# A change to a kernel

A Trainium2 kernel in Tile for eight cores. Each change is traced through the code before it is run; then its result is given, and at the end why.

## The inputs

From the reference program:

~~~python
kernel_name = 'mk_seq_preln_d2_jaxref_r8_7c1e3d'
~~~

The reference program's inputs, by name, type and shape, before any split over the cores:

~~~text
L0_attn_x: bfloat16 [8, 512, 256]
L0_attn_Wq: bfloat16 [256, 256]
L0_attn_Wk: bfloat16 [256, 64]
L0_attn_Wv: bfloat16 [256, 64]
L0_attn_Wo: bfloat16 [256, 256]
L0_ffn_router_w: bfloat16 [32, 256]
L0_ffn_w_gate: bfloat16 [32, 256, 96]
L0_ffn_w_up: bfloat16 [32, 256, 96]
L0_ffn_w_down: bfloat16 [32, 96, 256]
L1_attn_w_qkv: bfloat16 [256, 768]
L1_attn_b_qkv: bfloat16 [768]
L1_attn_w_out: bfloat16 [256, 256]
L1_attn_b_out: bfloat16 [256]
L1_ffn_gate_w: bfloat16 [16, 256]
L1_ffn_w1: bfloat16 [16, 176, 256]
L1_ffn_w2: bfloat16 [16, 256, 176]
L1_ffn_w3: bfloat16 [16, 176, 256]
L1_ffn_sw1: bfloat16 [352, 256]
L1_ffn_sw2: bfloat16 [256, 352]
L1_ffn_sw3: bfloat16 [352, 256]
~~~

## The kernel

This version passes the check below.

~~~python
import numpy as np
import ml_dtypes
import concourse.bass as bass
import concourse.tile as tile
from concourse import mybir
F32 = mybir.dt.float32
BF = mybir.dt.bfloat16
U32 = mybir.dt.uint32
ALU = mybir.AluOpType
AF = mybir.ActivationFunctionType
AX = mybir.AxisListType
PSUM = bass.MemoryType.PSUM
EPS = 1e-5
def input_shard_spec():
    return {"L0_attn_x": (("core_a", "core_b", "hbm"), None, None)}
def _tables():
    t = np.arange(512, dtype=np.float64)[:, None]
    inv = 1.0 / 10000.0 ** (np.arange(8, dtype=np.float64) / 8)
    ang = t * inv
    cos = np.concatenate([np.cos(ang), np.cos(ang)], 1)
    sin = np.concatenate([-np.sin(ang), np.sin(ang)], 1)
    tab = np.stack([cos, sin], 1).reshape(4, 128, 32).transpose(1, 0, 2).reshape(128, 128)
    iota = np.tile(np.arange(16), (128, 1))
    f = np.concatenate([tab, iota, np.full((128, 1), -0.5)], 1).astype(np.float32)
    b = np.eye(128).astype(ml_dtypes.bfloat16)
    return f, b
class K:
    def __init__(self, tc, ins, outs):
        self.tc, self.nc, self.ins, self.outs = tc, tc.nc, ins, outs
    def load(self, P):
        nc, ins = self.nc, self.ins
        f, b = _tables()
        fd = nc.inline_tensor(f, name="ftab")
        bd = nc.inline_tensor(b, name="btab")
        D = nc.sync.dma_start
        x0 = P.tile([128, 4, 256], BF, name="x0")
        xs = ins["L0_attn_x"][0].rearrange("(t p) d -> p t d", p=128)
        D(out=x0[:, 0:2, :], in_=xs[:, 0:2])
        ft = P.tile([128, 145], F32, name="ft")
        D(out=ft[:], in_=fd[:])
        idn = P.tile([128, 128], BF, name="idn")
        D(out=idn[:], in_=bd[:])
        wqkv0 = P.tile([128, 2, 384], BF, name="wqkv0")
        kt = lambda a: a.rearrange("(k p) n -> p k n", p=128)
        D(out=wqkv0[:, :, 0:256], in_=kt(ins["L0_attn_Wq"][:]))
        D(out=wqkv0[:, :, 256:320], in_=kt(ins["L0_attn_Wk"][:]))
        D(out=wqkv0[:, :, 320:384], in_=kt(ins["L0_attn_Wv"][:]))
        D(out=x0[:, 2:4, :], in_=xs[:, 2:4])
        wo0 = P.tile([128, 2, 256], BF, name="wo0")
        D(out=wo0[:], in_=kt(ins["L0_attn_Wo"][:]))
        rw = P.tile([32, 256], BF, name="rw")
        D(out=rw[:], in_=ins["L0_ffn_router_w"][:])
        gw = P.tile([16, 256], BF, name="gw")
        D(out=gw[:], in_=ins["L1_ffn_gate_w"][:])
        wg = P.tile([128, 2, 32, 96], BF, name="wg")
        wu = P.tile([128, 2, 32, 96], BF, name="wu")
        wd = P.tile([128, 2, 12, 256], BF, name="wd")
        wdd = ins["L0_ffn_w_down"][:].rearrange("e i d -> (e i) d").rearrange("(g p t) d -> p g t d", g=2, p=128)
        for g in range(2):
            es = slice(g * 16, g * 16 + 16)
            for w, nm in ((wg, "L0_ffn_w_gate"), (wu, "L0_ffn_w_up")):
                for k in range(2):
                    D(out=w[:, k, es, :], in_=ins[nm][es].rearrange("e (k p) i -> p k e i", p=128)[:, k])
            D(out=wd[:, g], in_=wdd[:, g])
        wqkv1 = P.tile([128, 2, 768], BF, name="wqkv1")
        D(out=wqkv1[:], in_=kt(ins["L1_attn_w_qkv"][:]))
        wo1 = P.tile([128, 2, 256], BF, name="wo1")
        D(out=wo1[:], in_=kt(ins["L1_attn_w_out"][:]))
        bias1 = P.tile([1, 1024], BF, name="bias1")
        D(out=bias1[:, 0:768], in_=ins["L1_attn_b_qkv"][:].unsqueeze(0))
        D(out=bias1[:, 768:1024], in_=ins["L1_attn_b_out"][:].unsqueeze(0))
        w1n, w3n = (P.tile([128, 2, 2816], BF, name=n) for n in ("w1t", "w3t"))
        w2n = P.tile([128, 2, 16, 176], BF, name="w2n")
        s1n, s3n = (P.tile([128, 2, 352], BF, name=n) for n in ("s1t", "s3t"))
        s2n = P.tile([128, 2, 352], BF, name="s2n")
        w1d, w3d = (ins[n][:].rearrange("e i d -> (e i) d") for n in ("L1_ffn_w1", "L1_ffn_w3"))
        for k in range(2):
            ks = slice(k * 128, k * 128 + 128)
            nc.sync.dma_start_transpose(out=w1n[:, k, :], in_=w1d[:, ks])
            nc.sync.dma_start_transpose(out=w3n[:, k, :], in_=w3d[:, ks])
            nc.sync.dma_start_transpose(out=s1n[:, k, :], in_=ins["L1_ffn_sw1"][:, ks])
            nc.sync.dma_start_transpose(out=s3n[:, k, :], in_=ins["L1_ffn_sw3"][:, ks])
        for k in range(2):
            ks = slice(k * 128, k * 128 + 128)
            D(out=w2n[:, k], in_=ins["L1_ffn_w2"][:, ks, :].rearrange("e p i -> p e i"))
            D(out=s2n[:, k, :], in_=ins["L1_ffn_sw2"][ks, :])
        self.__dict__.update({k: v for k, v in locals().items() if k not in ("self", "nc", "ins")})
        ones = P.tile([1, 128], BF, name="ones")
        nc.vector.memset(ones[:], 1.0)
        self.ones = ones
        self.kpad = [P.tile([128, 512], BF, name=f"kpad{i}") for i in range(4)]
        for t in self.kpad:
            nc.gpsimd.memset(t[:], 0.0)
        self.va = [P.tile([128, 4, 4, 17], BF, name="va0"), P.tile([128, 4, 16, 17], BF, name="va1")]
        for t in self.va:
            nc.gpsimd.memset(t[:, :, :, 16:17], 1.0)
        self.QT = P.tile([128, 2, 512], BF, name="QT")
        self.KT = P.tile([128, 4, 512], BF, name="KT")
        self.rl = P.tile([128, 2, 2, 2, 16], F32, name="rl")
        self.rwT = P.tile([128, 2, 32], BF, name="rwT")
        self.gwT = P.tile([128, 2, 16], BF, name="gwT")
        self.w2t = P.tile([128, 22, 256], BF, name="w2t")
        self.s2t = P.tile([128, 3, 256], BF, name="s2t")
    def mt(self, shape, dtype=F32):
        return self.pm.tile(shape, dtype, name="m", tag="m")
    def prep(self):
        nc = self.nc
        m = self.mt([128, 2, 64], BF)
        for k in range(2):
            nc.tensor.transpose(m[:, k, 0:32], self.rw[:, k * 128 : k * 128 + 128], self.idn[:32, :32])
            nc.tensor.transpose(m[:, k, 32:48], self.gw[:, k * 128 : k * 128 + 128], self.idn[:16, :16])
        nc.vector.tensor_copy(self.rwT[:], m[:, :, 0:32])
        nc.vector.tensor_copy(self.gwT[:], m[:, :, 32:48])
    def prep_w2(self, n, n_of):
        nc = self.nc
        w2f = self.w2n[:].rearrange("p k e i -> p k (e i)")
        ts = list(range(22))[n * 22 // n_of : (n + 1) * 22 // n_of]
        for a in range(0, len(ts), 4):
            tt = ts[a : a + 4]
            m = self.mt([128, 4, 256], BF)
            for j, t in enumerate(tt):
                for k in range(2):
                    nc.tensor.transpose(m[:, j, k * 128 : k * 128 + 128], w2f[:, k, t : t + 127 * 22 + 1 : 22], self.idn[:])
            nc.vector.tensor_copy(self.w2t[:, tt[0] : tt[0] + len(tt), :], m[:, : len(tt), :])
        if n == n_of - 1:
            m = self.mt([128, 3, 256], BF)
            for j, c in enumerate((128, 128, 96)):
                for k in range(2):
                    nc.tensor.transpose(m[:c, j, k * 128 : k * 128 + 128], self.s2n[:, k, j * 128 : j * 128 + c], self.idn[:])
            nc.vector.tensor_copy(self.s2t[:, 0:2, :], m[:, 0:2, :])
            nc.vector.tensor_copy(self.s2t[:96, 2, :], m[:96, 2, :])
    def lnT(self, src, dst):
        nc, W = self.nc, self.W
        st = W.tile([128, 6], F32, name="st")
        nc.vector.bn_stats(st[:], src)
        mv = W.tile([128, 2], F32, name="mv")
        nc.vector.bn_aggr(mv[:], st[:])
        ve = W.tile([128, 1], F32, name="ve")
        nc.vector.tensor_scalar(ve[:], mv[:, 1:2], EPS, None, op0=ALU.add)
        rs = W.tile([128, 1], F32, name="rs")
        nc.gpsimd.tensor_tensor(rs[:], ve[:], self.ft[:, 144:145], op=ALU.pow)
        xn = W.tile([128, 256], BF, name="xn")
        nc.vector.tensor_scalar(xn[:], src, mv[:, 0:1], rs[:], op0=ALU.subtract, op1=ALU.mult)
        m = self.mt([128, 2, 128], BF)
        for k in range(2):
            nc.tensor.transpose(m[:, k, :], xn[:, k * 128 : k * 128 + 128], self.idn[:])
        nc.scalar.copy(dst, m[:])
    def proj(self, l, i):
        nc, W = self.nc, self.W
        ts = slice(i * 128, i * 128 + 128)
        xT = W.tile([128, 2, 128], BF, name="xT")
        self.lnT(self.x0[:, i, :] if l == 0 else self.xr[i][:], xT[:])
        qb = W.tile([128, 256], BF, name="qb")
        kp = self.kpad[i]
        kpo = kp[:].rearrange("p (v g c) -> p v g c", v=2, g=8)
        if l == 0:
            m = self.mt([128, 384])
            for k in range(2):
                nc.tensor.matmul(m[:], xT[:, k, :], self.wqkv0[:, k, :], start=(k == 0), stop=(k == 1))
            nc.scalar.copy(self.va[0][:, i, :, 0:16], m[:, 320:384].rearrange("p (h d) -> p h d", d=16))
            cs = self.ft[:, i * 32 : i * 32 + 32].rearrange("p (a j d) -> p a j d", a=2, j=2)
            v = m[:, 0:320].rearrange("p (h j d) -> p h j d", j=2, d=8)
            bc = lambda a: cs[:, a].unsqueeze(1).to_broadcast([128, 20, 2, 8])
            t1 = W.tile([128, 20, 2, 8], F32, name="t1")
            t2 = W.tile([128, 20, 2, 8], F32, name="t2")
            nc.vector.tensor_tensor(t1[:], v, bc(0), op=ALU.mult)
            nc.vector.tensor_tensor(t2[:], v[:, :, ::-1, :], bc(1), op=ALU.mult)
            f1 = t1[:].rearrange("p h j d -> p (h j d)")
            f2 = t2[:].rearrange("p h j d -> p (h j d)")
            nc.vector.tensor_tensor(qb[:], f1[:, 0:256], f2[:, 0:256], op=ALU.add)
            kk = lambda f: f[:, 256:320].rearrange("p (h d) -> p h d", d=16).unsqueeze(2).to_broadcast([128, 4, 2, 16])
            for vv in range(2):
                o = kpo[:, vv].rearrange("p (h u) c -> p h u c", u=2)[:, :, :, vv * 16 : vv * 16 + 16]
                nc.gpsimd.tensor_tensor(o, kk(f1), kk(f2), op=ALU.add)
        else:
            m = self.mt([128, 512])
            for k in range(2):
                nc.tensor.matmul(m[:], xT[:, k, :], self.wqkv1[:, k, 0:512], start=(k == 0), stop=False)
            nc.tensor.matmul(m[:], self.ones[:], self.bias1[:, 0:512], start=False, stop=True)
            nc.scalar.copy(qb[:], m[:, 0:256])
            ki = m[:, 256:512].rearrange("p (g v d) -> p v g d", v=2, d=16)
            for vv in range(2):
                nc.vector.tensor_copy(kpo[:, vv, :, vv * 16 : vv * 16 + 16], ki[:, vv])
            m = self.mt([128, 256])
            for k in range(2):
                nc.tensor.matmul(m[:], xT[:, k, :], self.wqkv1[:, k, 512:768], start=(k == 0), stop=False)
            nc.tensor.matmul(m[:], self.ones[:], self.bias1[:, 512:768], start=False, stop=True)
            nc.scalar.copy(self.va[1][:, i, :, 0:16], m[:].rearrange("p (h d) -> p h d", d=16))
        m = self.mt([128, 6, 128], BF)
        for a in range(2):
            nc.tensor.transpose(m[:, a, :], qb[:, a * 128 : a * 128 + 128], self.idn[:])
        for a in range(4):
            nc.tensor.transpose(m[:, 2 + a, :], kp[:, a * 128 : a * 128 + 128], self.idn[:])
        nc.vector.tensor_copy(self.QT[:, :, ts], m[:, 0:2, :])
        nc.vector.tensor_copy(self.KT[:, :, ts], m[:, 2:6, :])
    def attn(self, l, half):
        nc, W = self.nc, self.W
        qt = [0, 1] if half == 0 else [2, 3]
        q0 = qt[0] * 128
        ysb = [W.tile([128, 256], BF, name=f"ysb{a}") for a in range(2)]
        for T in range(2):
            o = self.po.tile([128, 2, 8, 17], F32, name="o")
            for hl in range(8):
                r, v = hl // 2, hl % 2
                rs = slice(32 * r, 32 * r + 32)
                kv = (2 * T + r // 2) if l == 0 else 8 * T + hl
                pts = []
                for st in range(half + 1):
                    s = self.ps.tile([128, 512], F32, name="s")
                    diag = st == half
                    n = 384 if diag else 512
                    for jj in range(2):
                        j = 2 * st + jj
                        if diag and jj == 1:
                            os, qs = slice(256, 384), slice(q0 + 128, q0 + 256)
                        else:
                            os, qs = slice(jj * 256, jj * 256 + 256), slice(q0, q0 + 256)
                        nc.tensor.matmul(s[:, os], self.KT[rs, 2 * v + T, j * 128 : j * 128 + 128], self.QT[rs, T, qs], start=True, stop=True)
                    p = W.tile([128, 512], BF, name="pT", bufs=6)
                    nc.scalar.activation(p[:, :n], s[:, :n], AF.Exp, scale=0.25)
                    if diag:
                        pd = p[:].rearrange("p (a b) -> p a b", a=2)[:, :, 0:128]
                        nc.gpsimd.affine_select(out=pd, in_=pd, pattern=[[0, 2], [1, 128]], compare_op=ALU.is_ge, fill=0.0, base=0, channel_multiplier=-1)
                    pts.append(p)
                for a in range(2):
                    q = qt[a]
                    for j in range(q + 1):
                        c = (j % 2) * 256 + (a * 128 if not (j == 2 * half + 1) else 0)
                        nc.tensor.matmul(o[:, a, hl, :], pts[j // 2][:, c : c + 128], self.va[l][:, j, kv, :], start=(j == 0), stop=(j == q))
            rl = self.rl[:, l, half, T, :].rearrange("p (a h) -> p a h", a=2)
            nc.vector.reciprocal(rl, o[:, :, :, 16])
            for a in range(2):
                nc.vector.tensor_tensor(
                    ysb[a][:, T * 128 : T * 128 + 128].rearrange("p (h d) -> p h d", d=16),
                    o[:, a, :, 0:16], rl[:, a, :].unsqueeze(2).to_broadcast([128, 8, 16]), op=ALU.mult)
        for a in range(2):
            i = qt[a]
            m = self.mt([128, 2, 128], BF)
            for k in range(2):
                nc.tensor.transpose(m[:, k, :], ysb[a][:, k * 128 : k * 128 + 128], self.idn[:])
            yT = W.tile([128, 2, 128], BF, name="yT")
            nc.scalar.copy(yT[:], m[:])
            m = self.mt([128, 256])
            wo = self.wo0 if l == 0 else self.wo1
            for k in range(2):
                nc.tensor.matmul(m[:], yT[:, k, :], wo[:, k, :], start=(k == 0), stop=(k == 1 and l == 0))
            if l == 1:
                nc.tensor.matmul(m[:], self.ones[:], self.bias1[:, 768:1024], start=False, stop=True)
            xn = self.X.tile([128, 256], F32, name=f"xr{i}", bufs=4)
            nc.vector.tensor_tensor(xn[:], m[:], self.x0[:, i, :] if l == 0 else self.xr[i][:], op=ALU.add)
            self.xr[i] = xn
    def route(self, l, xT):
        nc, W = self.nc, self.W
        E = 32 if l == 0 else 16
        rT = self.rwT if l == 0 else self.gwT
        m = self.mt([128, E])
        for k in range(2):
            nc.tensor.matmul(m[:], xT[:, k, :], rT[:, k, :], start=(k == 0), stop=(k == 1))
        lg = W.tile([128, E], F32, name="lg")
        nc.vector.tensor_copy(lg[:], m[:])
        m8 = W.tile([128, 8], F32, name="m8")
        nc.vector.max(m8[:], lg[:])
        nm = W.tile([128, 1], F32, name="nm")
        nc.vector.tensor_scalar(nm[:], m8[:, 0:1], -1.0, None, op0=ALU.mult)
        ex = W.tile([128, E], F32, name="ex")
        sm = W.tile([128, 2], F32, name="sm")
        we = W.tile([128, E], F32, name="we")
        if l == 0:
            nc.scalar.activation(ex[:], lg[:], AF.Exp, bias=nm[:])
            mr = W.tile([128, E], F32, name="mr")
            nc.vector.match_replace(out=mr[:], in_to_replace=m8[:], in_values=lg[:], imm_value=-3e38)
            nc.vector.scalar_tensor_tensor(we[:], mr[:], -2e38, ex[:], op0=ALU.is_le, op1=ALU.mult, accum_out=sm[:, 0:1])
        else:
            nc.scalar.activation(ex[:], lg[:], AF.Exp, bias=nm[:], accum_out=sm[:, 0:1])
            ix = W.tile([128, 8], U32, name="ix")
            nc.vector.max_index(ix[:], m8[:], lg[:])
            ixf = W.tile([128, 2], F32, name="ixf")
            nc.vector.tensor_copy(ixf[:], ix[:, 0:2])
            mk = W.tile([128, E], F32, name="mk")
            nc.vector.tensor_scalar(mk[:], self.ft[:, 128:144], ixf[:, 0:1], None, op0=ALU.is_equal)
            nc.vector.scalar_tensor_tensor(mk[:], self.ft[:, 128:144], ixf[:, 1:2], mk[:], op0=ALU.is_equal, op1=ALU.add)
            nc.vector.tensor_tensor(we[:], ex[:], mk[:], op=ALU.mult)
        nc.vector.reciprocal(sm[:, 1:2], sm[:, 0:1])
        G = 2 if l == 0 else 1
        R = 8
        we2 = W.tile([128, 2, 16, 8], BF, name="we2")
        src = we[:].rearrange("p (g e) -> p g e", g=G).unsqueeze(3).to_broadcast([128, G, 16, R])
        nc.vector.tensor_scalar(we2[:, :G], src, sm[:, 1:2], 0.5, op0=ALU.mult, op1=ALU.mult)
        return we2, G
    def ffn(self, l, half):
        nc, W = self.nc, self.W
        qt = [0, 1] if half == 0 else [2, 3]
        xT = W.tile([128, 2, 256], BF, name="xTf")
        wb = [W.tile([128, 256], BF, name=f"wb{g}") for g in range(2 - l)]
        for a in range(2):
            cs = slice(a * 128, a * 128 + 128)
            self.lnT(self.xr[qt[a]][:], xT[:, :, cs])
            we2, G = self.route(l, xT[:, :, cs])
            m = self.mt([128, G, 128])
            for g in range(G):
                nc.tensor.matmul(m[:, g, :], we2[:, g].rearrange("p e r -> p (e r)"), self.idn[:], start=True, stop=True)
            for g in range(G):
                nc.scalar.copy(wb[g][:, cs], m[:, g, :])
        steps = []
        if l == 0:
            for g in range(2):
                fg = [w[:, :, g * 16 : g * 16 + 16, :].rearrange("p k e i -> p k (e i)") for w in (self.wg, self.wu)]
                for t in range(0, 12, 2):
                    steps.append(([(fg[0][:, :, t + d : t + d + 127 * 12 + 1 : 12], fg[1][:, :, t + d : t + d + 127 * 12 + 1 : 12], self.wd[:, g, t + d, :], 128) for d in range(2)], wb[g]))
        else:
            sh = [(self.s1n[:, :, c * 128 : c * 128 + n], self.s3n[:, :, c * 128 : c * 128 + n], self.s2t[:n, c, :], n) for c, n in ((0, 128), (1, 128), (2, 96))]
            steps.append((sh[0:2], None))
            steps.append((sh[2:3], None))
            for t in range(0, 22, 2):
                steps.append(([(self.w1n[:, :, t + d : t + d + 127 * 22 + 1 : 22], self.w3n[:, :, t + d : t + d + 127 * 22 + 1 : 22], self.w2t[:, t + d, :], 128) for d in range(2)], wb[0]))
        y = self.py.tile([128, 2, 256], F32, name="y")
        first = True
        for si, (tl, w) in enumerate(steps):
            P = tl[0][3]
            n = len(tl)
            g = self.pg.tile([128, 2, 256], F32, name="g", tag="g")
            u = self.pg.tile([128, 2, 256], F32, name="u", tag="g")
            for d, (a, b, c, pp) in enumerate(tl):
                for k in range(2):
                    nc.tensor.matmul(g[:pp, d, :], a[:, k, :], xT[:, k, :], start=(k == 0), stop=(k == 1))
                for k in range(2):
                    nc.tensor.matmul(u[:pp, d, :], b[:, k, :], xT[:, k, :], start=(k == 0), stop=(k == 1))
            th = W.tile([128, 2, 256], BF, name="th", bufs=3)
            nc.scalar.activation(th[:P, :n], g[:P, :n], AF.Tanh, scale=0.5)
            uw = W.tile([128, 2, 256], BF, name="uw", bufs=3)
            if w is not None:
                nc.vector.tensor_tensor(uw[:], u[:], w[:].unsqueeze(1).to_broadcast([128, 2, 256]), op=ALU.mult)
            else:
                nc.vector.tensor_scalar(uw[:P, :n], u[:P, :n], 0.5, None, op0=ALU.mult)
            gg = W.tile([128, 2, 256], BF, name="gg", bufs=3)
            nc.vector.scalar_tensor_tensor(gg[:P, :n], th[:P, :n], 1.0, g[:P, :n], op0=ALU.add, op1=ALU.mult)
            h = W.tile([128, 2, 256], BF, name="h", bufs=4)
            nc.gpsimd.tensor_tensor(h[:P, :n], gg[:P, :n], uw[:P, :n], op=ALU.mult)
            last = si == len(steps) - 1
            for d, (a, b, c, pp) in enumerate(tl):
                for q in range(2):
                    nc.tensor.matmul(y[:, q, :], h[:pp, d, q * 128 : q * 128 + 128], c, start=first, stop=(last and d == n - 1), skip_group_check=True)
                    first = False
        for a in range(2):
            i = qt[a]
            if l == 0:
                xn = self.X.tile([128, 256], F32, name=f"xr{i}", bufs=4)
                nc.vector.tensor_tensor(xn[:], y[:, a, :], self.xr[i][:], op=ALU.add)
                self.xr[i] = xn
            else:
                nc.vector.tensor_tensor(self.xo[:, i, :], y[:, a, :], self.xr[i][:], op=ALU.add)
def kernel(tc, ins, outs):
    nc = tc.nc
    s = K(tc, ins, outs)
    with tc.sbuf_pool(name="P", bufs=1) as P:
        s.load(P)
        s.xo = P.tile([128, 4, 256], BF, name="xo")
        every = P.tile([128, 8, 1024], BF, name="every")
        with tc.sbuf_pool(name="W", bufs=2) as s.W, tc.sbuf_pool(name="X", bufs=4) as s.X, \
             tc.psum_pool(name="pg", bufs=3) as s.pg, tc.psum_pool(name="py", bufs=1) as s.py, \
             tc.psum_pool(name="ps", bufs=2) as s.ps, tc.psum_pool(name="po", bufs=1) as s.po, \
             tc.psum_pool(name="pm", bufs=1) as s.pm:
            s.xr = [None] * 4
            for i in range(4):
                s.proj(0, i)
            s.attn(0, 0)
            s.prep()
            s.ffn(0, 0)
            s.attn(0, 1)
            s.ffn(0, 1)
            s.proj(1, 0)
            s.proj(1, 1)
            s.attn(1, 0)
            s.prep_w2(0, 1)
            s.ffn(1, 0)
            s.proj(1, 2)
            s.proj(1, 3)
            s.attn(1, 1)
            s.ffn(1, 1)
        with tc.collective(replica_groups=[list(range(8))], shared_outs=[every[:]], sems=1) as cc:
            (recv,) = cc.sems
            inc = cc.remote_dma_broadcast_einops(every[:], s.xo[:].rearrange("p t d -> p (t d)"), remote_sem=recv, repeat="R p f -> S p R f")
            cc.wait_inc(recv, 16, acquire=[every[:]])
        ov = outs[0].rearrange("r (t p) d -> p r t d", p=128)
        for r in range(8):
            nc.sync.dma_start(out=ov[:, r], in_=every[:, r, :].rearrange("p (t d) -> p t d", t=4))
~~~

## The check

Each version is built for the chip and then run in the instruction-level simulator with its race detector on. The run must end, and the outputs must be finite and agree with the reference within bounds. A version can fail by a data race, a semaphore race, a deadlock, NaN or inf, wrong values, a read of memory that it has not written, or a refusal by the build. The simulator fills memory that was never written with NaN and refuses most reads of bytes that still belong to an earlier tile. Tile gives a tile its slot at its first write; tiles of one tag take their slots in the order in which the code first writes them, while other ready work may be reordered; a deadlock over slots is found when the kernel is built.

## Change 1, to the kernel above

~~~diff
--- before.py
+++ after.py
@@ -102,8 +102,13 @@
         self.w2t = P.tile([128, 22, 256], BF, name="w2t")
         self.s2t = P.tile([128, 3, 256], BF, name="s2t")
     def mt(self, shape, dtype=F32):
-        return self.pm.tile(shape, dtype, name="m", tag="m")
+        if self.sfx == "f":
+            return self.pg.tile(shape, dtype, name="mf", tag="g")
+        return self.ps.tile(shape, dtype, name="m", tag="s")
+    def wt(self, shape, dtype, name):
+        return self.W.tile(shape, dtype, name=name + self.sfx)
     def prep(self):
+        self.sfx = "a"
         nc = self.nc
         m = self.mt([128, 2, 64], BF)
         for k in range(2):
@@ -111,41 +116,41 @@
             nc.tensor.transpose(m[:, k, 32:48], self.gw[:, k * 128 : k * 128 + 128], self.idn[:16, :16])
         nc.vector.tensor_copy(self.rwT[:], m[:, :, 0:32])
         nc.vector.tensor_copy(self.gwT[:], m[:, :, 32:48])
-    def prep_w2(self, n, n_of):
+    def prep_w2(self, c):
         nc = self.nc
         w2f = self.w2n[:].rearrange("p k e i -> p k (e i)")
-        ts = list(range(22))[n * 22 // n_of : (n + 1) * 22 // n_of]
-        for a in range(0, len(ts), 4):
-            tt = ts[a : a + 4]
+        tt = list(range(22))[4 * c : 4 * c + 4]
+        if tt:
             m = self.mt([128, 4, 256], BF)
             for j, t in enumerate(tt):
                 for k in range(2):
                     nc.tensor.transpose(m[:, j, k * 128 : k * 128 + 128], w2f[:, k, t : t + 127 * 22 + 1 : 22], self.idn[:])
             nc.vector.tensor_copy(self.w2t[:, tt[0] : tt[0] + len(tt), :], m[:, : len(tt), :])
-        if n == n_of - 1:
+        else:
             m = self.mt([128, 3, 256], BF)
-            for j, c in enumerate((128, 128, 96)):
+            for j, n in enumerate((128, 128, 96)):
                 for k in range(2):
-                    nc.tensor.transpose(m[:c, j, k * 128 : k * 128 + 128], self.s2n[:, k, j * 128 : j * 128 + c], self.idn[:])
+                    nc.tensor.transpose(m[:n, j, k * 128 : k * 128 + 128], self.s2n[:, k, j * 128 : j * 128 + n], self.idn[:])
             nc.vector.tensor_copy(self.s2t[:, 0:2, :], m[:, 0:2, :])
             nc.vector.tensor_copy(self.s2t[:96, 2, :], m[:96, 2, :])
     def lnT(self, src, dst):
-        nc, W = self.nc, self.W
-        st = W.tile([128, 6], F32, name="st")
+        nc = self.nc
+        st = self.wt([128, 6], F32, "st")
         nc.vector.bn_stats(st[:], src)
-        mv = W.tile([128, 2], F32, name="mv")
+        mv = self.wt([128, 2], F32, "mv")
         nc.vector.bn_aggr(mv[:], st[:])
-        ve = W.tile([128, 1], F32, name="ve")
+        ve = self.wt([128, 1], F32, "ve")
         nc.vector.tensor_scalar(ve[:], mv[:, 1:2], EPS, None, op0=ALU.add)
-        rs = W.tile([128, 1], F32, name="rs")
+        rs = self.wt([128, 1], F32, "rs")
         nc.gpsimd.tensor_tensor(rs[:], ve[:], self.ft[:, 144:145], op=ALU.pow)
-        xn = W.tile([128, 256], BF, name="xn")
+        xn = self.wt([128, 256], BF, "xn")
         nc.vector.tensor_scalar(xn[:], src, mv[:, 0:1], rs[:], op0=ALU.subtract, op1=ALU.mult)
         m = self.mt([128, 2, 128], BF)
         for k in range(2):
             nc.tensor.transpose(m[:, k, :], xn[:, k * 128 : k * 128 + 128], self.idn[:])
         nc.scalar.copy(dst, m[:])
     def proj(self, l, i):
+        self.sfx = "a"
         nc, W = self.nc, self.W
         ts = slice(i * 128, i * 128 + 128)
         xT = W.tile([128, 2, 128], BF, name="xT")
@@ -194,19 +199,20 @@
         nc.vector.tensor_copy(self.QT[:, :, ts], m[:, 0:2, :])
         nc.vector.tensor_copy(self.KT[:, :, ts], m[:, 2:6, :])
     def attn(self, l, half):
+        self.sfx = "a"
         nc, W = self.nc, self.W
         qt = [0, 1] if half == 0 else [2, 3]
         q0 = qt[0] * 128
         ysb = [W.tile([128, 256], BF, name=f"ysb{a}") for a in range(2)]
         for T in range(2):
             o = self.po.tile([128, 2, 8, 17], F32, name="o")
-            for hl in range(8):
+            for hl in (0, 2, 4, 6, 1, 3, 5, 7):
                 r, v = hl // 2, hl % 2
                 rs = slice(32 * r, 32 * r + 32)
                 kv = (2 * T + r // 2) if l == 0 else 8 * T + hl
                 pts = []
                 for st in range(half + 1):
-                    s = self.ps.tile([128, 512], F32, name="s")
+                    s = self.ps.tile([128, 512], F32, name="s", tag="s")
                     diag = st == half
                     n = 384 if diag else 512
                     for jj in range(2):
@@ -216,7 +222,7 @@
                         else:
                             os, qs = slice(jj * 256, jj * 256 + 256), slice(q0, q0 + 256)
                         nc.tensor.matmul(s[:, os], self.KT[rs, 2 * v + T, j * 128 : j * 128 + 128], self.QT[rs, T, qs], start=True, stop=True)
-                    p = W.tile([128, 512], BF, name="pT", bufs=6)
+                    p = W.tile([128, 512], BF, name="pT", bufs=8)
                     nc.scalar.activation(p[:, :n], s[:, :n], AF.Exp, scale=0.25)
                     if diag:
                         pd = p[:].rearrange("p (a b) -> p a b", a=2)[:, :, 0:128]
@@ -287,7 +293,8 @@
         src = we[:].rearrange("p (g e) -> p g e", g=G).unsqueeze(3).to_broadcast([128, G, 16, R])
         nc.vector.tensor_scalar(we2[:, :G], src, sm[:, 1:2], 0.5, op0=ALU.mult, op1=ALU.mult)
         return we2, G
-    def ffn(self, l, half):
+    def dispatch(self, l, half):
+        self.sfx = "a"
         nc, W = self.nc, self.W
         qt = [0, 1] if half == 0 else [2, 3]
         xT = W.tile([128, 2, 256], BF, name="xTf")
@@ -301,6 +308,13 @@
                 nc.tensor.matmul(m[:, g, :], we2[:, g].rearrange("p e r -> p (e r)"), self.idn[:], start=True, stop=True)
             for g in range(G):
                 nc.scalar.copy(wb[g][:, cs], m[:, g, :])
+        return xT, wb
+    def ffn(self, l, half, disp, inter=()):
+        self.sfx = "f"
+        inter = list(inter)
+        nc, W = self.nc, self.W
+        qt = [0, 1] if half == 0 else [2, 3]
+        xT, wb = disp
         steps = []
         if l == 0:
             for g in range(2):
@@ -336,6 +350,8 @@
             nc.vector.scalar_tensor_tensor(gg[:P, :n], th[:P, :n], 1.0, g[:P, :n], op0=ALU.add, op1=ALU.mult)
             h = W.tile([128, 2, 256], BF, name="h", bufs=4)
             nc.gpsimd.tensor_tensor(h[:P, :n], gg[:P, :n], uw[:P, :n], op=ALU.mult)
+            if inter and si > 3:
+                inter.pop(0)()
             last = si == len(steps) - 1
             for d, (a, b, c, pp) in enumerate(tl):
                 for q in range(2):
@@ -358,25 +374,29 @@
         every = P.tile([128, 8, 1024], BF, name="every")
         with tc.sbuf_pool(name="W", bufs=2) as s.W, tc.sbuf_pool(name="X", bufs=4) as s.X, \
              tc.psum_pool(name="pg", bufs=3) as s.pg, tc.psum_pool(name="py", bufs=1) as s.py, \
-             tc.psum_pool(name="ps", bufs=2) as s.ps, tc.psum_pool(name="po", bufs=1) as s.po, \
-             tc.psum_pool(name="pm", bufs=1) as s.pm:
+             tc.psum_pool(name="ps", bufs=3) as s.ps, tc.psum_pool(name="po", bufs=1) as s.po:
             s.xr = [None] * 4
-            for i in range(4):
-                s.proj(0, i)
+            s.prep()
+            s.proj(0, 0)
+            s.proj(0, 1)
             s.attn(0, 0)
-            s.prep()
-            s.ffn(0, 0)
+            d0a = s.dispatch(0, 0)
+            s.proj(0, 2)
+            s.proj(0, 3)
             s.attn(0, 1)
-            s.ffn(0, 1)
+            d0b = s.dispatch(0, 1)
+            s.ffn(0, 0, d0a)
             s.proj(1, 0)
             s.proj(1, 1)
             s.attn(1, 0)
-            s.prep_w2(0, 1)
-            s.ffn(1, 0)
+            d1a = s.dispatch(1, 0)
+            s.ffn(0, 1, d0b, [lambda c=c: s.prep_w2(c) for c in (5, 4, 3, 2, 1, 0, 6)])
             s.proj(1, 2)
             s.proj(1, 3)
             s.attn(1, 1)
-            s.ffn(1, 1)
+            d1b = s.dispatch(1, 1)
+            s.ffn(1, 0, d1a)
+            s.ffn(1, 1, d1b)
         with tc.collective(replica_groups=[list(range(8))], shared_outs=[every[:]], sems=1) as cc:
             (recv,) = cc.sems
             inc = cc.remote_dma_broadcast_einops(every[:], s.xo[:].rearrange("p t d -> p (t d)"), remote_sem=recv, repeat="R p f -> S p R f")
~~~

### Trace

1. Hunks in order.
 - `mt` now picks `pg` tag "g" when `sfx` is "f", else `ps` tag "s". `wt` appends `sfx` to names.
 - `prep` sets `sfx`.
 - `prep_w2(c)` handles one chunk of up to four tiles, or the shared weights.
 - `lnT` uses `wt`. `proj` and `attn` set `sfx` to "a".
 - The head order becomes 0,2,4,6,1,3,5,7. `s` gets tag "s". `pT` goes from 6 to 8 buffers.
 - `ffn` splits into `dispatch` and `ffn`, with `inter` callbacks when `si > 3`.
 - `ps` goes from 2 to 3, `pm` goes away, and the call order changes.

2. Is `sfx` always set before use? `load` calls neither `mt` nor `wt`, and `s.prep()` runs first with `self.sfx = "a"`. Every `lnT` call comes from `proj` or `dispatch`, both of which set "a". Only `prep_w2`, called inside `ffn`, sees "f". The attribute exists at every use.

3. PSUM banks: `pg` 3, `py` 1, `ps` 3, `po` 1, total 8. The largest `mt` shapes are [128,512] F32 and [128,4,256] BF, each 2048 bytes; [128,6,128] BF is 1536. `g` is 2·256·4 = 2048. `o` is 2·8·17·4 = 1088. Each tile fits one 2 KiB bank, and all 8 banks are used exactly.

4. SBUF growth is two more `pT` buffers, 2·1024 bytes; the renamed lnT tiles replace the old names. Persistent tiles add to about 133 KB (`wg`, `wu`, `wd` 36864, the three expert tiles 33792, `w2t` 11264, `every` 16384, the rest). `W` and `X` add roughly 55 KB. The total is far more than 5 KiB under the about 208 KiB usable.

5. Can the shared tag "s" lock up? Trace `attn(0,1)`: head 0 writes s#0 and s#1, head 2 writes s#2, then its second tile needs the slot of s#0. That slot frees when `nc.scalar.activation(p[:, :n], ...)` has read it, which needs a `pT` slot. With 8, `pT` holds four heads' pairs; a pair frees after its `o` matmuls. `o` of T=1 waits for T=0's reciprocal and multiplies, all earlier in code. The later `m` transposes of `ysb` take slots after every `s`. Each wait points to earlier code, so no cycle forms.

6. Can tag "g" with 3 slots lock up in `ffn(0,1)`? At si=4: `g`, `u`, then `mf` take three first writes in order. `g` frees after `gg`, `u` after `uw`, `mf` after the copy to `w2t`. None of those readers needs a later "g" tile: `th`, `uw`, `gg` have 3 buffers, and `h` has 4 and waits only on earlier y matmuls. At si=5 `g` takes a slot that an earlier tile of the tag left. Waits again point backward.

7. Are all chunks run? For l=0 there are 2·6 = 12 steps, so si = 4..11 gives 8 chances for 7 callbacks. `pop(0)` runs c=5,4,3,2,1,0,6. c=5 slices [20:24] to tiles 20 and 21; c=0 gives 0..3; c=6 slices [24:28] to empty and enters the else branch. `w2t` gets 0..21, and `s2t` gets two full parts and 96 rows of the third. The copies read only `m[:, : len(tt), :]`, `m[:, 0:2, :]` and `m[:96, 2, :]`, each written. The lambda binds `c=c`. The first readers of `w2t` and `s2t` are in `ffn(1,0)`, later in code.

8. Do dispatch results survive until their ffn? Tag `xTf`, 2 buffers: d0a takes slot 0 and d0b slot 1; then `ffn(0,0)` reads slot 0. d1a takes slot 0 after that, `ffn(0,1)` reads slot 1, and d1b takes slot 1. `wb0` follows the same sequence, and `wb1` only occurs for d0a and d0b. At most two are live. No release waits for a tile that must come after it.

9. Residual state under the new order. `dispatch(0,0)` reads `xr[0]`, `xr[1]` from `attn(0,0)`; `attn(0,1)` changes only 2 and 3; `ffn(0,0)` adds to `xr[0]`, `xr[1]` still from `attn(0,0)`. `attn(1,0)` then replaces 0 and 1, while `ffn(0,1)` adds to 2 and 3 from `attn(0,1)`. `proj(1,2)` follows that. `ffn(1,0)` adds to the l=1 `xr[0]`, `xr[1]`. Each tag `xr{i}` sees three tiles against four buffers. All sums use the right version.

10. Does any overwrite of QT, KT or `kpad` come too soon? `attn(0,0)` reads K tiles 0 and 1 only (j ≤ 1), written by `proj(0,0)` and `proj(0,1)`. `proj(1,0)` overwrites columns 0:128 after `attn(0,1)` in code. In `kpad` both layers write the `vv * 16` span of each of 8 groups, so the zeros stay. `va[0]` and `va[1]` are separate. Tile orders the write after the earlier reads.

11. Head order. hl = 0,2,4,6 gives r = 0,1,2,3, so adjacent score matmuls now use different row tiles. The Trainium skill's page on PSUM says different row tiles may not access one bank at once. Each head has its own `s` tile, hence its own bank. Both pieces of one `s` use the same `rs`. On reuse of a slot, the ACT read of the old scores lies between the writers. The indices `o[:, a, hl, :]` and `kv` still follow `hl`.

12. Accumulation bits. In `o`, each (a, hl) group runs j = 0..q to its end before the next `start` in code order; the same page says a later `first_mm` clears bits and not data, so finished columns stay. Could the next head's `start` overtake an open group? The head's tiles are produced on ACT in code order, and the matmuls into one bank stand in that order on PE. In `y`, only the first matmul has start; the inserted transposes go to a "g" bank, never to the bank of `y`.

13. Moved `prep`: it reads `rw`, `gw` and `idn`, loaded by DMA in `load`, and writes `rwT`, `gwT`, allocated there. Its copies read columns 0:32 and 32:48, both transposed into. It merely waits longer for the `rw` and `gw` loads. In `prep_w2`, `w2n` and `s2n` are likewise loaded earlier in code. No engine gets a new kind of operand: transposes keep BF output into BF tiles, and no GpSimd instruction touches PSUM.

14. Forecast: no fault is met. The riskiest new access is the `mf` tile sharing tag "g" with the live `g` and `u`; three slots and `nc.vector.tensor_copy(self.w2t[...], m[...])`, which frees it without a later tile, close it. Some doubt remains over reordering of matmuls into `o` with the deeper `pT`. A pass is expected.

Verdict before the run: it passes the check (chance of passing: 88 in 100).

### Result

The version passed the check.

## Why change 1 passed

A near version read memory that it had not written, or went out of bounds:

~~~text
concourse.bass_interp.WorkerFailure: Worker process crashed during simulation: 1 (exit code 1), 2 (exit code 1), 3 (exit code 1), 4 (exit code 1), 5 (exit code 1), 6 (exit code 1), 7 (exit code 1), 8 (exit code 1)
Worker 1 raised RuntimeError: Attempt to read data for sbuf tensor w2t_171 (id: 37) accessed memory that's uninitialized
(The other workers' errors are in this exception's `raised`, and on stderr.)
~~~

From that version to this one:

~~~diff
--- before.py
+++ after.py
@@ -351,5 +351,5 @@
             h = W.tile([128, 2, 256], BF, name="h", bufs=4)
             nc.gpsimd.tensor_tensor(h[:P, :n], gg[:P, :n], uw[:P, :n], op=ALU.mult)
-            if inter and si % 2:
+            if inter and si > 3:
                 inter.pop(0)()
             last = si == len(steps) - 1
@@ -391,5 +391,5 @@
             s.attn(1, 0)
             d1a = s.dispatch(1, 0)
-            s.ffn(0, 1, d0b, [lambda c=c: s.prep_w2(c) for c in (6, 0, 1, 2, 3, 4, 5)])
+            s.ffn(0, 1, d0b, [lambda c=c: s.prep_w2(c) for c in (5, 4, 3, 2, 1, 0, 6)])
             s.proj(1, 2)
             s.proj(1, 3)
~~~

The place where this could most easily have broken is the spreading of `prep_w2` over the steps of `ffn(0, 1, d0b, ...)`. Nothing runs a callback that is still in `inter` when the step loop ends.

At l=0 there are 2·6 = 12 steps, si 0 to 11. `if inter and si > 3:` is true at si = 4 to 11, which gives 8 chances for 7 callbacks. The last runs at si = 10, and the list is empty by si = 11. So c = 5, 4, 3, 2, 1, 0 write `w2t` tiles 0 to 21, and c = 6 takes the else branch and writes `s2t`. Both are read first in `ffn(1, 0, d1a)`.

The near version has `if inter and si % 2:`, true only at si = 1, 3, 5, 7, 9, 11, which is six chances. With its order (6, 0, 1, 2, 3, 4, 5), c = 5 stays in the list, so `w2t` tiles 20 and 21 are never written. Its message names `w2t_171` as uninitialized. The reader is likely the y matmul through `self.w2t[:, t + d, :]` at t = 20; the message does not name it.

The rule that the bytes of `w2t` need a writer before their read comes from the check's text and the message; the count comes from the code. Nothing was run on a chip.

The trace in hindsight. Step 7 decided it. It counted 12 steps, 8 chances (si = 4..11) and 7 callbacks, and checked that chunk 5 covers tiles 20 and 21 and that the empty slice at c = 6 leads to `s2t`. That is the count the near version fails, with 6 chances for 7 callbacks. 

Step 14 named the `mf` tile on tag "g" as the riskiest access; the near run shows that the callback count was the closer risk, though step 7 had already closed it. The pass settles for the simulator the doubt about matmuls into `o` with the deeper `pT`, and the slot reasoning of steps 5 and 6 for the build. It says nothing about the chip. No step rested on left-out lines.

To carry over. When one-off preparation is moved into callbacks popped inside a step loop, count the steps that meet the condition against the callbacks, and check that all of them have run before the first reader of what they write.
